# A change to a kernel

A Trainium2 kernel in raw Bass. Each change is traced through the code before it is run; then its result is given, and at the end why.

## The reference

~~~python
import numpy as np
import jax
import jax.numpy as jnp
def _softmax(x, axis=-1):
    return jax.nn.softmax(x, axis=axis)
def _gelu(x):
    return jax.nn.gelu(x, approximate=True)
def _silu(x):
    return jax.nn.silu(x)
def _sigmoid(x):
    return jax.nn.sigmoid(x)
def _layernorm(x, axis=-1, eps=1e-05):
    m = jnp.mean(x, axis=axis, keepdims=True)
    v = jnp.var(x, axis=axis, keepdims=True)
    return (x - m) / jnp.sqrt(v + eps)
def _scatter_add(tgt, idx, src, axis=0):
    return tgt.at[idx].add(src)
def _segment_sum(src, seg, n):
    return jax.ops.segment_sum(src, seg, n)
kernel_name = 'mk_conv_seq_d2_conv_nchw256_r2_a24d8c'
def setup_inputs(seed: int=0):
    np.random.seed(seed)
    _w = jnp.asarray
    def _rec_inputs():
        import jax
        import jax.numpy as jnp
        _gk = jax.random.key(seed)
        x = 7.22e-05 + 1 * jax.random.normal(jax.random.fold_in(_gk, 1), (8, 128, 32, 32), jnp.float32)
        return x
    x = _rec_inputs()
    def _L0_conv_setup():
        import jax, jax.numpy as jnp
        import numpy as np
        C = 128
        def _conv1x1(x, w, b):
            return jnp.einsum('oc,bchw->bohw', w, x) + b[None, :, None, None]
        key = jax.random.key(seed)
        ks = jax.random.split(key, 10)
        scale = 1.0 / np.sqrt(C)
        inp = {'x': jax.random.normal(ks[0], (8, C, 32, 32), dtype=jnp.float32), 'theta_w': jax.random.uniform(ks[1], (C, C), jnp.float32, -scale, scale), 'theta_b': jax.random.uniform(ks[2], (C,), jnp.float32, -scale, scale), 'phi_w': jax.random.uniform(ks[3], (C, C), jnp.float32, -scale, scale), 'phi_b': jax.random.uniform(ks[4], (C,), jnp.float32, -scale, scale), 'g_w': jax.random.uniform(ks[5], (C, C), jnp.float32, -scale, scale), 'g_b': jax.random.uniform(ks[6], (C,), jnp.float32, -scale, scale), 'wz_w': jax.random.uniform(ks[7], (C, C), jnp.float32, -scale, scale), 'wz_b': jax.random.uniform(ks[8], (C,), jnp.float32, -scale, scale), 'w': jnp.float32(0.5)}
        return inp
    _L0_conv_all = _L0_conv_setup()
    _L0_conv_in = {k: v for k, v in _L0_conv_all.items() if k in ('theta_w', 'theta_b', 'phi_w', 'phi_b', 'g_w', 'g_b', 'wz_w', 'wz_b', 'w')}
    del _L0_conv_all
    def _L1_conv_setup():
        import jax, jax.numpy as jnp
        import numpy as np
        B, C, H, W = (4, 128, 32, 32)
        CK = C // 8
        key = jax.random.key(seed)
        ks = jax.random.split(key, 9)
        s = 0.02
        return {'x': jax.random.normal(ks[0], (B, C, H, W), dtype=jnp.float32), 'Wq': jax.random.normal(ks[1], (CK, C), dtype=jnp.float32) * s, 'bq': jnp.zeros((CK,), dtype=jnp.float32), 'Wk': jax.random.normal(ks[2], (CK, C), dtype=jnp.float32) * s, 'bk': jnp.zeros((CK,), dtype=jnp.float32), 'Wv': jax.random.normal(ks[3], (C, C), dtype=jnp.float32) * s, 'bv': jnp.zeros((C,), dtype=jnp.float32), 'gamma': jnp.asarray(0.01, dtype=jnp.float32), 'Wf': jax.random.normal(ks[4], (C, 2 * C), dtype=jnp.float32) * s, 'bf': jnp.zeros((C,), dtype=jnp.float32)}
    _L1_conv_all = _L1_conv_setup()
    _L1_conv_in = {k: v for k, v in _L1_conv_all.items() if k in ('Wq', 'bq', 'Wk', 'bk', 'Wv', 'bv', 'gamma', 'Wf', 'bf')}
    del _L1_conv_all
    return {'x': x, 'L0_conv_theta_w': _L0_conv_in['theta_w'], 'L0_conv_theta_b': _L0_conv_in['theta_b'], 'L0_conv_phi_w': _L0_conv_in['phi_w'], 'L0_conv_phi_b': _L0_conv_in['phi_b'], 'L0_conv_g_w': _L0_conv_in['g_w'], 'L0_conv_g_b': _L0_conv_in['g_b'], 'L0_conv_wz_w': _L0_conv_in['wz_w'], 'L0_conv_wz_b': _L0_conv_in['wz_b'], 'L0_conv_w': _L0_conv_in['w'], 'L1_conv_Wq': _L1_conv_in['Wq'], 'L1_conv_bq': _L1_conv_in['bq'], 'L1_conv_Wk': _L1_conv_in['Wk'], 'L1_conv_bk': _L1_conv_in['bk'], 'L1_conv_Wv': _L1_conv_in['Wv'], 'L1_conv_bv': _L1_conv_in['bv'], 'L1_conv_gamma': _L1_conv_in['gamma'], 'L1_conv_Wf': _L1_conv_in['Wf'], 'L1_conv_bf': _L1_conv_in['bf']}
def reference(x, L0_conv_theta_w, L0_conv_theta_b, L0_conv_phi_w, L0_conv_phi_b, L0_conv_g_w, L0_conv_g_b, L0_conv_wz_w, L0_conv_wz_b, L0_conv_w, L1_conv_Wq, L1_conv_bq, L1_conv_Wk, L1_conv_bk, L1_conv_Wv, L1_conv_bv, L1_conv_gamma, L1_conv_Wf, L1_conv_bf):
    import jax
    import jax.numpy as jnp
    def _L0_conv_ref(x, theta_w, theta_b, phi_w, phi_b, g_w, g_b, wz_w, wz_b, w):
        import jax, jax.numpy as jnp
        import numpy as np
        C = 128
        def _conv1x1(x, w, b):
            return jnp.einsum('oc,bchw->bohw', w, x) + b[None, :, None, None]
        B, Ch, H, W = x.shape
        N = H * W
        theta = _conv1x1(x, theta_w, theta_b).reshape(B, Ch, N)
        phi = _conv1x1(x, phi_w, phi_b).reshape(B, Ch, N)
        g = _conv1x1(x, g_w, g_b).reshape(B, Ch, N)
        scores = jnp.einsum('bcn,bcm->bnm', theta, phi)
        attn = jax.nn.softmax(scores, axis=-1)
        y = jnp.einsum('bnm,bcm->bnc', attn, g)
        y = y.reshape(B, Ch, H, W)
        z = (1.0 - w) * x + w * _conv1x1(y, wz_w, wz_b)
        return z
    def _L1_conv_ref(x, Wq, bq, Wk, bk, Wv, bv, gamma, Wf, bf):
        import jax, jax.numpy as jnp
        import numpy as np
        B, C, H, W = (4, 128, 32, 32)
        CK = C // 8
        b, c, h, w = x.shape
        n = h * w
        xf = x.reshape(b, c, n)
        q = jnp.einsum('oc,bcn->bon', Wq, xf) + bq[None, :, None]
        k = jnp.einsum('oc,bcn->bon', Wk, xf) + bk[None, :, None]
        v = jnp.einsum('oc,bcn->bon', Wv, xf) + bv[None, :, None]
        d_k = q.shape[1]
        att = jnp.einsum('bdi,bdj->bij', q, k) / jnp.sqrt(jnp.asarray(d_k, x.dtype))
        att = jax.nn.softmax(att, axis=-1)
        out = jnp.einsum('bcj,bij->bci', v, att).reshape(b, c, h, w)
        out = gamma * out
        cat = jnp.concatenate([out, x], axis=1)
        fused = jnp.einsum('oc,bchw->bohw', Wf, cat) + bf[None, :, None, None]
        return fused
    def _gn(v, G=32, eps=1e-05):
        B_, C_, H_, W_ = v.shape
        g = v.reshape(B_, G, C_ // G, H_, W_)
        m = jnp.mean(g, axis=(2, 3, 4), keepdims=True)
        s = jnp.var(g, axis=(2, 3, 4), keepdims=True)
        return ((g - m) / jnp.sqrt(s + eps)).reshape(v.shape)
    def _ln_c(v, eps=1e-06):
        m = jnp.mean(v, axis=1, keepdims=True)
        s = jnp.var(v, axis=1, keepdims=True)
        return (v - m) / jnp.sqrt(s + eps)
    def _ln_t(v, eps=1e-05):
        m = jnp.mean(v, axis=-1, keepdims=True)
        s = jnp.var(v, axis=-1, keepdims=True)
        return (v - m) / jnp.sqrt(s + eps)
    def _to_tokens(v):
        B_, C_, H_, W_ = v.shape
        return v.reshape(B_, C_, H_ * W_).transpose(0, 2, 1)
    def _from_tokens(t, like):
        B_, C_, H_, W_ = like.shape
        return t.transpose(0, 2, 1).reshape(B_, C_, H_, W_)
    x = _L0_conv_ref(x, L0_conv_theta_w, L0_conv_theta_b, L0_conv_phi_w, L0_conv_phi_b, L0_conv_g_w, L0_conv_g_b, L0_conv_wz_w, L0_conv_wz_b, L0_conv_w)
    x = _L1_conv_ref(x, L1_conv_Wq, L1_conv_bq, L1_conv_Wk, L1_conv_bk, L1_conv_Wv, L1_conv_bv, L1_conv_gamma, L1_conv_Wf, L1_conv_bf)
    return x
_drawn_inputs = setup_inputs
def setup_inputs(seed=0):
    import zlib
    import numpy as np
    out = dict(_drawn_inputs(seed))
    spreads = {'L1_conv_bq': (0.0, 2.0),
     'L1_conv_bk': (0.0, 2.0),
     'L1_conv_bv': (0.0, 2.0),
     'L1_conv_bf': (0.0, 0.1)}
    factors = {'L0_conv_phi_b': 64.0, 'L1_conv_Wq': 64.0, 'L1_conv_Wk': 64.0, 'L1_conv_Wv': 64.0}
    for name, (base, spread) in spreads.items():
        noise = np.random.default_rng([zlib.crc32(name.encode()), seed]).standard_normal(out[name].shape)
        drawn = base * np.exp(spread * noise) if base else spread * noise
        out[name] = jnp.asarray(drawn.astype(out[name].dtype))
    for name, factor in factors.items():
        out[name] = (out[name] * factor).astype(out[name].dtype)
    return out
~~~

## The kernel

This version passes the check below. Parts that the changes do not touch are left out, as marked.

~~~python
from contextlib import ExitStack
import concourse.bass as bass
from concourse import mybir
B, C, N, CK = 8, 128, 1024, 16
P = 128
HALF = N // 2
TPB = HALF // P
KT = N // P
CPB = 4
ROW = 32
KROWS = 3 * ROW
BLOCKS = []
for _i in range(B + 2):
    if _i < B:
        BLOCKS.append((0, _i, 0))
    _between = [(1, _i - 2, 1)] if 0 <= _i - 2 else []
    _second = [(0, _i, 1)] if _i < B else []
    BLOCKS += _second + _between if _i == B - 1 else _between + _second
    if 0 <= _i - 1 < B:
        BLOCKS.append((1, _i - 1, 0))
UNITS = TPB * len(BLOCKS)
PERIOD = 16
LOOP_FROM, LOOP_TRIPS = 20, 5
LOOP_TO = LOOP_FROM + PERIOD * LOOP_TRIPS
LAST_STEP = UNITS + 5
def block_index(layer, b, h):
    return BLOCKS.index((layer, b, h))
def _schedule():
    at = {k: ([], []) for k in range(LAST_STEP)}
    def put(k, when, *groups):
        at[k][when].extend(groups)
    for n in range(4):
        put(n, 1, ("g", 0, n))
    put(4, 1, ("theta", 1, 0))
    put(5, 1, ("theta", 1, 1))
    put(6, 1, ("phi", 1, 0))
    put(7, 0, ("phi", 1, 1))
    put(8, 0, ("y", 0, 0))
    put(8, 1, ("setup", 0, 0))
    put(9, 1, ("z", 0, 0))
    put(10, 1, ("k", 0, 0))
    put(11, 0, ("q", 0, 0))
    put(11, 1, ("g", 1, 0))
    put(12, 0, ("y", 0, 1))
    put(12, 1, ("g", 1, 1))
    put(13, 0, ("g", 1, 2))
    put(13, 1, ("z", 0, 1))
    put(14, 0, ("f", 0, 0))
    put(14, 1, ("g", 1, 3))
    put(15, 0, ("v", 0, 0))
    put(15, 1, ("k", 0, 1))
    put(16, 0, ("v", 0, 1))
    put(16, 1, ("q", 0, 1))
    put(17, 0, ("theta", 2, 0))
    put(17, 1, ("v", 0, 2))
    put(18, 0, ("theta", 2, 1))
    put(18, 1, ("v", 0, 3))
    put(19, 0, ("phi", 2, 0))
    put(19, 1, ("phi", 2, 1))
    for i in range(2, B):
        k = LOOP_FROM + PERIOD * (i - 2)
        put(k, 0, ("y", i - 1, 0))
        put(k, 1, ("f", i - 2, 1))
        put(k + 1, 1, ("z", i - 1, 0))
        put(k + 2, 0, ("g", i, 0))
        put(k + 2, 1, ("y", i - 1, 1))
        put(k + 3, 0, ("g", i, 1))
        put(k + 3, 1, ("g", i, 2))
# ... lines 69 to 78 left out
        put(k + 10, 1, ("r", i - 2, 1))
        put(k + 11, 1, ("theta", i + 1, 0))
        put(k + 12, 0, ("theta", i + 1, 1))
        put(k + 13, 0, ("phi", i + 1, 0))
        put(k + 14, 0, ("phi", i + 1, 1))
        for n in range(4):
            put(k + 12 + n, 1, ("v", i - 1, n))
    t = LOOP_FROM + PERIOD * (B - 3)
    put(t + 7, 1, ("q", B - 2, 0))
    put(t + 8, 0, ("f", B - 2, 0))
    put(t + 8, 1, ("k", B - 2, 0))
    put(t + 9, 1, ("k", B - 2, 1))
    put(t + 10, 0, ("y", B - 1, 0))
    put(t + 11, 0, ("z", B - 1, 0))
    for n in range(4):
        put(t + 10 + n, 1, ("v", B - 2, n))
    put(t + 12, 0, ("f", B - 2, 1))
    put(t + 14, 0, ("y", B - 1, 1))
    put(t + 14, 1, ("q", B - 2, 1))
    put(t + 15, 0, ("z", B - 1, 1))
    put(t + 15, 1, ("k", B - 1, 0))
    put(t + 16, 0, ("r", B - 3, 1))
    put(t + 16, 1, ("k", B - 1, 1))
    put(t + 17, 0, ("f", B - 1, 0))
    put(t + 17, 1, ("q", B - 1, 0))
    for n in range(4):
        put(t + 18 + n, 1, ("v", B - 1, n))
    put(t + 19, 0, ("r", B - 2, 0))
    put(t + 20, 0, ("f", B - 1, 1))
    put(t + 22, 1, ("q", B - 1, 1))
    put(t + 23, 0, ("r", B - 2, 1))
    put(t + 27, 0, ("r", B - 1, 0))
    put(t + 30, 1, ("r", B - 1, 1))
    return at
SCHEDULE = _schedule()
ORDER = {}
for _k in range(LAST_STEP):
    for _g in SCHEDULE[_k][0] + SCHEDULE[_k][1]:
        ORDER[_g] = len(ORDER)
LOOP_GROUPS = sum(len(SCHEDULE[k][0] + SCHEDULE[k][1]) for k in range(LOOP_FROM))
GROUPS_PER_PERIOD = sum(len(SCHEDULE[k][0] + SCHEDULE[k][1]) for k in range(LOOP_FROM, LOOP_FROM + PERIOD))
HURRIED = {0: (6, 6, 7, 7), 1: (10, 10, 11, 11), 2: (16, 16, 17, 17), 30: (126, 126, 127, 127), 31: (128, 128, 130, 131)}
VALUE_STEPS = [HURRIED.get(gb, tuple(TPB * gb + 6 + c for c in range(CPB))) for gb in range(len(BLOCKS))]
SPLIT_X = {2: 1, 15: 2, **{LOOP_FROM + PERIOD * (i - 2) + 9: i + 1 for i in range(2, B - 1)}}
KEEP_X = {0: 0, 5: 1, **{LOOP_FROM + PERIOD * (i - 2) + 5: i for i in range(2, B)}}
LOAD_X = {0: 1, 6: 2, **{LOOP_FROM + PERIOD * (i - 2) + 7: i + 1 for i in range(2, B - 1)}}
WARM_UP = 9
W_THETA, W_PHI, W_G, W_Z, W_F2, W_F1, W_V, W_Q = range(0, 8 * P, P)
W_K = W_Q + CK
W_COLS = 7 * P + 2 * CK
SPLIT_COLS = 5 * P
def build(nc, x, weights_t, columns, qk_bias, g_bias, gates, out):
    f32, f32r = mybir.dt.float32, mybir.dt.float32r
    ALU, ACT, AX = mybir.AluOpType, mybir.ActivationFunctionType, mybir.AxisListType
    with ExitStack() as ctx:
        def sb(name, shape, dt=f32):
            return ctx.enter_context(nc.sbuf_tensor(name, shape, dt))
        def sem(name):
            return ctx.enter_context(nc.semaphore(name))
# ... lines 138 to 157 left out
        x_hi = sb("x_hi", [P, N], f32r)
        x_lo = sb("x_lo", [P, N], f32r)
        x_keep_0 = sb("x_keep_0", [P, N])
        x_keep = sb("x_keep", [P, N])
        theta_hi = sb("theta_hi", [P, N], f32r)
        theta_lo = sb("theta_lo", [P, N], f32r)
        phi_hi = sb("phi_hi", [P, N], f32r)
        phi_lo = sb("phi_lo", [P, N], f32r)
        proj_full = sb("proj_full", [P, 2, HALF])
        g_full = sb("g_full", [P, N])
        g_hi = sb("g_hi", [P, N], f32r)
        g_lo = sb("g_lo", [P, N], f32r)
        v_full = sb("v_full", [P, N])
        v_hi = sb("v_hi", [P, N], f32r)
        v_lo = sb("v_lo", [P, N], f32r)
        q_op = sb("q_op", [KROWS, N], f32r)
        k_op = sb("k_op", [KROWS, N], f32r)
        probs = sb("probs", [P, 2, N])
        pt_hi = sb("pt_hi", [P, 2, KT, HALF], f32r)
        pt_lo = sb("pt_lo", [P, 2, KT, HALF], f32r)
        neg_max = sb("neg_max", [P, 4])
        row_sum = sb("row_sum", [P, 4, TPB])
# ... lines 180 to 185 left out
        ut = sb("ut", [P, 2, HALF])
        y_full = sb("y_full", [P, HALF])
        y_hi = sb("y_hi", [P, HALF], f32r)
        y_lo = sb("y_lo", [P, HALF], f32r)
        z_full = sb("z_full", [P, HALF])
        z_hi = sb("z_hi", [P, N], f32r)
        z_lo = sb("z_lo", [P, N], f32r)
        f_part = sb("f_part", [P, N])
        o_sb = sb("o_sb", [P, N])
        def theta_of(b):
            return (v_hi, v_lo) if b == 0 else (theta_hi, theta_lo)
        def phi_of(b):
            return (z_hi, z_lo) if b == 0 else (phi_hi, phi_lo)
        def q_of(b):
            return {B - 2: theta_lo, B - 1: theta_hi}.get(b, q_op)
        def k_of(b):
            return {B - 2: phi_lo, B - 1: phi_hi}.get(b, k_op)
        def v_of(b):
            return {B - 2: (x_hi, x_lo), B - 1: (g_hi, g_lo)}.get(b, (v_hi, v_lo))
        def f_of(b):
            return x_keep_0 if b == B - 2 else f_part
        scores = ctx.enter_context(nc.psum_tensor("scores", [P, 2, N], f32))
        trans = ctx.enter_context(nc.psum_tensor("trans", [P, N], f32))
        accum = ctx.enter_context(nc.psum_tensor("accum", [P, HALF], f32))
        misc = ctx.enter_context(nc.psum_tensor("misc", [P, HALF], f32))
# ... lines 211 to 247 left out
        g_split = sem("g_split")
        v_split = sem("v_split")
# ... lines 250 to 253 left out
        def units(k, it):
            return k + 1 + PERIOD * it
        def banks(k, bank, it):
            return 2 * k + bank + 1 + 2 * PERIOD * it
        def blocks(gb, it):
            return gb + 1 + (PERIOD // TPB) * it
        def chunks(gb, c, it):
            return CPB * gb + c + 1 + PERIOD * it
        def groups(group, it):
            n = ORDER[group]
            if not isinstance(it, int) and n < LOOP_GROUPS:
                kind, b, h = group
                n = max(n, ORDER[kind, b + 1, h] - GROUPS_PER_PERIOD)
            return n + 1 + GROUPS_PER_PERIOD * it
        def halves(b, h, it, each=1):
            return each * (2 * b + h + 1) + 2 * each * it
        def ops(kind, b, h, it):
            before = [g for g in ORDER if g[0] in ("q", "k") and ORDER[g] <= ORDER[(kind, b, h)]]
            return len(before) + 4 * it
        def projection(kind, b, h, it):
            return 8 * b + 4 * (kind == "phi") + 2 * h + 2 + 8 * it
        def out_count(gb, it):
            return sum(1 for n in range(gb + 1) if BLOCKS[n][0] == 1) + 2 * it
        def cols(h):
            return slice(h * HALF, (h + 1) * HALF)
        def f(ap):
            return ap.bitcast(f32)
        def steps(engine, emit):
            for k in range(LOOP_FROM):
                emit(k, 0)
            with engine.Fori(0, LOOP_TRIPS) as it:
                for k in range(LOOP_FROM, LOOP_FROM + PERIOD):
                    emit(k, it)
            for k in range(LOOP_TO, LAST_STEP):
                emit(k, 0)
        def slot(gb):
            layer, _, h = BLOCKS[gb]
            return 2 * layer + h
        def last_of_slot(gb):
            layer, b, h = BLOCKS[gb]
            return block_index(layer, b - 1, h) if b else gb - PERIOD // TPB
        def drained_block(k):
            ended = [gb for gb in range(len(BLOCKS)) if VALUE_STEPS[gb][-1] == k - 1]
            return ended[0] if ended else None
        def value_quarter(kind, quarter):
            full = (g_full if kind == "g" else v_full)[:, :].rearrange("p (q n c) -> p q n c", q=4, n=2)
            main, cross = (misc[:, :].rearrange("p (n s c) -> p n s c", n=2, s=2)[:, :, s, :] for s in (0, 1))
            return full[:, quarter, :, :], main, cross
        def summed_block(k):
            gb, off = divmod(k - 5, TPB)
            return gb if off == 0 and 0 <= gb < len(BLOCKS) else None
        block = ctx.enter_context(nc.Block())
        @block.sync
        def _(sp):
            for h in range(2):
                sp.dma_start(x_raw[:, cols(h)], x[0, :, cols(h)]).then_inc(x_first[h], 16)
            sp.dma_start(col[:, :], columns).then_inc(small_loaded, 16)
            sp.dma_start(qk_b[:, :], qk_bias).then_inc(small_loaded, 16)
# ... lines 312 to 314 left out
            def emit(k, it):
                if k in LOAD_X:
                    b = LOAD_X[k]
                    sp.wait_ge(x_kept, b + it)
                    sp.dma_start(x_raw[:, :], x[b + it]).then_inc(x_loaded, 16)
                gb = drained_block(k)
                if gb is not None and BLOCKS[gb][0] == 1:
                    _, b, h = BLOCKS[gb]
                    sp.wait_ge(out_ready, out_count(gb, it))
                    sp.dma_start(out[b + it, :, cols(h)], o_sb[:, cols(h)]).then_inc(stored[h], 16)
            steps(sp, emit)
            for h in range(2):
                sp.wait_ge(stored[h], 16 * B)
        @block.tensor
        def _(pe):
            def three(dst, hi_l, lo_l, hi_r, lo_r):
                nc.tensor.matmul(dst, hi_l, hi_r, start=True, stop=False)
                nc.tensor.matmul(dst, hi_l, lo_r, start=False, stop=False)
                return nc.tensor.matmul(dst, lo_l, hi_r, start=False, stop=True)
            def unit_scores(k, it):
# ... lines 335 to 340 left out
                elif t == 0 and layer == 0:
                    pe.wait_ge(proj_split, projection("phi", b, 1, it))
                if t == 0 and layer == 1:
                    ops = [("q", b, h)] + [("k", b, 0), ("k", b, 1)]
                    pe.wait_ge(misc_drained, groups(max(ops, key=ORDER.get), it))
                for half in range(2):
                    if k == 0 and half == 1:
                        pe.wait_ge(proj_split, 8)
                    dst = scores[:, k % 2, cols(half)]
                    if layer == 0:
                        queries = slice(TPB * h + t, N, KT)
                        (t_hi, t_lo), (p_hi, p_lo) = theta_of(b), phi_of(b)
                        last = three(dst, t_hi[:, queries], t_lo[:, queries], p_hi[:, cols(half)], p_lo[:, cols(half)])
                    else:
                        q0 = h * HALF + t * P
                        last = nc.tensor.matmul(dst, q_of(b)[0:KROWS, q0:q0 + P], k_of(b)[0:KROWS, cols(half)],
                                                start=True, stop=True)
                last.then_inc(scores_ready, 1)
            def unit_transposes(k, it):
                pe.wait_ge(probs_ready, units(k, it))
                for bank in range(2):
                    if k >= 1:
                        pe.wait_ge(pt_lo_ready, banks(k - 1, bank, it))
                    for n in range(4 * bank, 4 * bank + 4):
                        last = nc.tensor.transpose(trans[:, n * P:(n + 1) * P], probs[:, k % 2, n * P:(n + 1) * P],
                                                   ident[:, :])
                    last.then_inc(trans_ready, 1)
            def value_chunk(gb, c, it):
                layer, b, h = BLOCKS[gb]
                hi, lo = (g_hi, g_lo) if layer == 0 else v_of(b)
                last_block = gb == len(BLOCKS) - 1
                if c == 0:
                    if not last_block:
                        pe.wait_ge(pt_lo_ready, banks(TPB * gb + TPB - 1, 1, it))
                    pe.wait_ge(g_split if layer == 0 else v_split, halves(b, 1, it, 2))
                    if gb:
                        pe.wait_ge(accum_drained, blocks(gb - 1, it))
                tiles, queries = range(2 * c, 2 * c + 2), slice(0, HALF)
                if last_block:
                    pair, part = divmod(c, 2)
                    if part == 0:
                        pe.wait_ge(pt_lo_ready, banks(TPB * gb + 2 * pair + 1, 1, it))
                    tiles, queries = range(4 * part, 4 * part + 4), slice(pair * 2 * P, (pair + 1) * 2 * P)
                dst = accum[:, queries]
                for n in tiles:
                    tile = slice(n * P, (n + 1) * P)
                    p_hi, p_lo = pt_hi[:, gb % 2, n, queries], pt_lo[:, gb % 2, n, queries]
                    nc.tensor.matmul(dst, hi[:, tile], p_hi, start=(n == 0), stop=False)
                    nc.tensor.matmul(dst, hi[:, tile], p_lo, start=False, stop=False)
                    last = nc.tensor.matmul(dst, lo[:, tile], p_hi, start=False, stop=(n == KT - 1))
                last.then_inc(pv_done, 1)
            def small(group, it):
                kind, b, h = group
                if ORDER[group]:
                    pe.wait_ge(misc_drained, ORDER[group] + GROUPS_PER_PERIOD * it)
                if kind in ("theta", "phi"):
                    w0 = W_THETA if kind == "theta" else W_PHI
                    pe.wait_ge(x_split, 2 * (b + 1) + 2 * it)
                    last = three(misc[:, :], w_hi[:, w0:w0 + P], w_lo[:, w0:w0 + P], x_hi[:, cols(h)], x_lo[:, cols(h)])
                elif kind in ("g", "v"):
# ... lines 401 to 403 left out
                    else:
                        pe.wait_ge(z_split, halves(b, h // 2, it, 2))
                        m_hi, m_lo, w = z_hi, z_lo, wv_parts[:, :, :]
                    for n in range(2):
# ... lines 408 to 415 left out
                elif kind == "z":
                    pe.wait_ge(y_split, halves(b, h, it, 2))
                    last = three(misc[:, :], w_hi[:, W_Z:W_Z + P], w_lo[:, W_Z:W_Z + P], y_hi[:, :], y_lo[:, :])
                elif kind in ("q", "k"):
                    i = 0 if kind == "q" else 1
                    pe.wait_ge(z_split, halves(b, h, it, 2))
                    last = three(misc[0:KROWS, :], wqk_hi[:, i, :], wqk_lo[:, i, :], z_hi[:, cols(h)], z_lo[:, cols(h)])
                elif kind == "f":
                    last = three(misc[:, :], w_hi[:, W_F2:W_F2 + P], w_lo[:, W_F2:W_F2 + P],
                                 z_hi[:, cols(h)], z_lo[:, cols(h)])
                elif kind == "r":
                    pe.wait_ge(diag_ready, 2 * out_count(block_index(1, b, h), it))
                    nc.tensor.matmul(misc[:, :], ones_r[:, :], diag_hi[:, :], start=True, stop=False)
# ... lines 429 to 440 left out
            for h in range(2):
                pe.wait_ge(x_split, h + 1)
                for i, w0 in enumerate((W_THETA, W_PHI)):
                    three(scores[:, i, cols(h)], w_hi[:, w0:w0 + P], w_lo[:, w0:w0 + P],
                          x_hi[:, cols(h)], x_lo[:, cols(h)]).then_inc(first_ready, 1)
            def emit(k, it):
                if 0 <= k < UNITS:
                    unit_scores(k, it)
                if k == 0:
                    pe.wait_ge(rest_split, 2)
                    pe.wait_ge(ident_ready, 2)
                if k == 10:
                    pe.wait_ge(wqk_split, 2)
                if k == 14:
                    pe.wait_ge(wv_split, 2)
                before, after = SCHEDULE[k]
                for group in before:
                    small(group, it)
                for gb in range(len(BLOCKS)):
                    for c in range(CPB):
                        if VALUE_STEPS[gb][c] == k:
                            value_chunk(gb, c, it)
                for group in after:
# ... lines 464 to 468 left out
        def _(act):
            act.dma_start(w_all[:, 0:2 * P], weights_t[:, 0:2 * P]).then_inc(weights_loaded, 16)
            act.wait_ge(consts_ready, 1)
            nc.scalar.activation(warm[:, :], ones[:, 0:1], ACT.Exp)
            for h in range(2):
                act.wait_ge(x_first[h], 16)
                nc.scalar.activation(x_hi[:, cols(h)], x_raw[:, cols(h)], ACT.Copy).then_inc(x_first_hi, 1)
            act.wait_ge(small_loaded, 64)
            for n, (h, i) in enumerate(((0, 0), (0, 1), (1, 0), (1, 1))):
                act.wait_ge(first_ready, n + 1)
                hi, _ = theta_of(0) if i == 0 else phi_of(0)
                nc.scalar.activation(hi[:, cols(h)], scores[:, i, cols(h)], ACT.Identity,
                                     bias=col[:, i:i + 1]).then_inc(first_hi, 1)
            def unit_exp(k, it):
                gb, t = divmod(k, TPB)
                act.wait_ge(max_ready, units(k, it))
                if k >= 2:
                    act.wait_ge(trans_ready, banks(k - 2, 1, it))
                if t == 0 and gb >= 5:
                    act.wait_ge(r_inv_ready, blocks(last_of_slot(gb), it))
                nc.scalar.activation(probs[:, k % 2, :], scores[:, k % 2, :], ACT.Exp, bias=neg_max[:, k % 4:k % 4 + 1],
                                     accum_out=row_sum[:, slot(gb), t:t + 1]).then_inc(probs_ready, 1)
            def unit_hi(k, it):
                gb, t = divmod(k, TPB)
                for bank in range(2):
                    act.wait_ge(trans_ready, banks(k, bank, it))
                    if t == 0 and bank == 0 and gb >= 2:
                        act.wait_ge(pv_done, chunks(gb - 2, CPB - 1, it))
                    nc.scalar.activation(pt_hi[:, gb % 2, 4 * bank:4 * bank + 4, t * P:(t + 1) * P],
                                         trans[:, cols(bank)].rearrange("p (n q) -> p n q", n=4),
                                         ACT.Copy).then_inc(pt_hi_ready, 1)
            def small(group, it):
                kind, b, h = group
                if kind not in ("theta", "phi", "v", "q", "k", "f", "r"):
                    return
                act.wait_ge(misc_ready, groups(group, it))
                if kind == "v":
                    quarter, main, _ = value_quarter(kind, h)
                    if b > 0 and h % 2 == 0:
                        act.wait_ge(v_split, halves(b - 1, h // 2, it, 2))
                    nc.scalar.activation(quarter, main, ACT.Copy).then_inc(v_copied, 1)
                    return
                if kind in ("theta", "phi"):
                    c = 0 if kind == "theta" else 1
                    if projection(kind, b, h, 0) > 4:
                        act.wait_ge(proj_split, projection(kind, b, h, it) - 4)
                    nc.scalar.activation(proj_full[:, h, :], misc[:, :], ACT.Identity,
                                         bias=col[:, c:c + 1]).then_inc(misc_drained, 1)
                elif kind in ("q", "k"):
                    dst, c = (q_of(b), 0) if kind == "q" else (k_of(b), 1)
                    nc.scalar.activation(dst[0:KROWS, cols(h)], misc[0:KROWS, :], ACT.Identity,
                                         bias=qk_b[0:KROWS, c:c + 1]).then_inc(op_hi_ready, 1)
                elif kind == "f":
                    if b > 0 and b != B - 2:
                        last = (1, b - 2 if b == B - 1 else b - 1, h)
                        act.wait_ge(out_ready, out_count(block_index(*last), it))
                    if (b, h) == (0, 0):
                        act.wait_ge(setup_done, 1)
                    nc.scalar.activation(f_of(b)[:, cols(h)], misc[:, :], ACT.Identity,
                                         bias=f_bias[:, :]).then_inc(misc_drained, 1)
                else:
                    nc.scalar.activation(r_rows[:, :], misc[:, :], ACT.Copy).then_inc(misc_drained, 1)
            def keep_x(b, it):
                act.wait_ge(x_split, 2 * b + 2 + 2 * it)
                if b >= 2:
                    act.wait_ge(misc_drained, groups(("z", b - 1, 1), it))
                dst = x_keep_0 if b == 0 else x_keep
                nc.scalar.activation(dst[:, :], x_raw[:, :], ACT.Identity, scale=keep[:, 0:1],
                                     bias=keep[:, 1:2]).then_inc(x_kept, 1)
            def emit(k, it):
                gb = drained_block(k)
                if gb is not None and BLOCKS[gb][0] == 0:
                    _, b, h = BLOCKS[gb]
                    act.wait_ge(pv_done, chunks(gb, CPB - 1, it))
                    if b > 0:
                        act.wait_ge(misc_ready, groups(("y", b - 1, h), it))
                    nc.scalar.activation(ut[:, h, :], accum[:, :], ACT.Copy).then_inc(accum_drained, 1)
                if 0 <= k - 2 < UNITS:
# ... lines 547 to 551 left out
                if k in KEEP_X:
                    if k == 0:
                        act.wait_ge(keep_made, 2)
                    keep_x(KEEP_X[k], it)
            steps(act, emit)
        @block.vector
        def _(dve):
# ... lines 559 to 590 left out
            def unit_max(k, it):
                dve.wait_ge(scores_ready, units(k, it))
                if k >= 4:
                    dve.wait_ge(probs_ready, units(k - 4, it))
                nc.vector.tensor_reduce(neg_max[:, k % 4:k % 4 + 1], scores[:, k % 2, :], AX.X, ALU.max,
                                        negate=True).then_inc(max_ready, 1)
            def unit_lo(k, it):
                gb, t = divmod(k, TPB)
                for bank in range(2):
                    dve.wait_ge(pt_hi_ready, banks(k, bank, it))
                    if t == 0 and bank == 0 and gb >= 2:
                        dve.wait_ge(pv_done, chunks(gb - 2, CPB - 1, it))
                    at = (slice(None), gb % 2, slice(4 * bank, 4 * bank + 4), slice(t * P, (t + 1) * P))
                    nc.vector.tensor_tensor(pt_lo[at], trans[:, cols(bank)].rearrange("p (n q) -> p n q", n=4),
                                            f(pt_hi[at]), ALU.subtract).then_inc(pt_lo_ready, 1)
            def small(group, it):
                kind, b, h = group
                if kind in ("theta", "phi", "f", "r"):
                    return
                if kind in ("q", "k"):
                    dve.wait_ge(op_hi_ready, ops(kind, b, h, it))
                    dst, c, r0 = (q_of(b), 0, ROW) if kind == "q" else (k_of(b), 1, 2 * ROW)
                    rows = slice(r0, r0 + ROW)
                    nc.vector.scalar_tensor_tensor(dst[rows, cols(h)], misc[rows, :], qk_b[rows, c:c + 1],
                                                   f(dst[rows, cols(h)]), ALU.add,
                                                   ALU.subtract).then_inc(misc_drained, 1)
                    return
                dve.wait_ge(misc_ready, groups(group, it))
                four = misc[:, :].rearrange("p (n c) -> p n c", n=4)
                if kind in ("g", "v"):
                    quarter, main, cross = value_quarter(kind, h)
                    if kind == "g":
                        if b > 0 and h % 2 == 0:
                            dve.wait_ge(g_split, halves(b - 1, h // 2, it, 2))
                        nc.vector.tensor_tensor(quarter, main, g_bias_rows[:, :].unsqueeze(1).broadcast_to([P, 2, P]),
                                                ALU.add).then_inc(g_biased, 1)
                        dve.wait_ge(g_biased, 4 * b + h + 1 + 4 * it)
                    else:
                        dve.wait_ge(v_copied, 4 * b + h + 1 + 4 * it)
                    nc.vector.tensor_tensor(quarter, cross, quarter, ALU.add).then_inc(misc_drained, 1)
                elif kind == "y":
                    if 2 * b + h:
                        dve.wait_ge(y_split, halves(b, h, it, 2) - 2)
                    gb = block_index(0, b, h)
                    dve.wait_ge(r_inv_ready, blocks(gb, it))
                    nc.vector.tensor_tensor(y_full[:, :].rearrange("p (n c) -> p n c", n=4), four,
                                            r_inv[:, slot(gb), :].unsqueeze(2).broadcast_to([P, 4, P]),
                                            ALU.mult).then_inc(misc_drained, 1)
                elif kind == "z":
                    if 2 * b + h:
                        dve.wait_ge(z_split, halves(b, h, it, 2) - 2)
                    dve.wait_ge(x_kept, b + 1 + it)
                    keep_of = x_keep_0 if b == 0 else x_keep
                    nc.vector.scalar_tensor_tensor(z_full[:, :], misc[:, :], gate[:, 0:1], keep_of[:, cols(h)],
                                                   ALU.mult, ALU.add).then_inc(misc_drained, 1)
                else:
# ... lines 647 to 685 left out
        def _(pool):
            nc.gpsimd.memset(zero[:, :], 0.0).then_inc(zero_ready, 1)
            nc.gpsimd.memset(ident[:, :], 0.0).then_inc(ident_ready, 1)
            pool.wait_ge(zero_ready, 1)
            def round_to(hi, full):
                return nc.gpsimd.tensor_tensor(hi, full, zero[:, :].broadcast_to([P, full.shape[1]]), ALU.add)
            def split_x(b, it):
                pool.wait_ge(x_loaded, 16 * b + 16 * it)
                pool.wait_ge(misc_ready, groups(("g", b - 1, 3), it))
                round_to(x_hi[:, :], x_raw[:, :]).then_inc(x_split, 1)
                pool.wait_ge(x_split, 2 * b + 1 + 2 * it)
                nc.gpsimd.tensor_tensor(x_lo[:, :], x_raw[:, :], f(x_hi[:, :]), ALU.subtract).then_inc(x_split, 1)
            def parts(full, hi, lo, done, count):
                round_to(hi, full).then_inc(done, 1)
                pool.wait_ge(done, count - 1)
                nc.gpsimd.tensor_tensor(lo, full, f(hi), ALU.subtract).then_inc(done, 1)
            def small(group, it):
                kind, b, h = group
                if kind not in ("theta", "phi", "g", "v", "y", "z"):
                    return
                if kind in ("g", "v"):
                    if h % 2 == 0:
                        return
                    h = h // 2
                pool.wait_ge(misc_drained, groups(group, it))
                if kind in ("theta", "phi"):
                    hi, lo = (theta_hi, theta_lo) if kind == "theta" else (phi_hi, phi_lo)
                    parts(proj_full[:, h, :], hi[:, cols(h)], lo[:, cols(h)], proj_split, projection(kind, b, h, it))
                    return
                if kind == "g":
                    if b > 0:
                        pool.wait_ge(pv_done, chunks(block_index(0, b - 1, 1), CPB - 1, it))
                    parts(g_full[:, cols(h)], g_hi[:, cols(h)], g_lo[:, cols(h)], g_split, halves(b, h, it, 2))
                elif kind == "v":
                    if b > 0 and b != B - 2:
                        last = (0, b, 1) if b == B - 1 else (1, b - 1, 1)
                        pool.wait_ge(pv_done, chunks(block_index(*last), CPB - 1, it))
                    hi, lo = v_of(b)
                    parts(v_full[:, cols(h)], hi[:, cols(h)], lo[:, cols(h)], v_split, halves(b, h, it, 2))
                elif kind == "y":
                    if 2 * b + h:
                        last = ("z", b, 0) if h else ("z", b - 1, 1)
                        pool.wait_ge(misc_ready, groups(last, it))
                    parts(y_full[:, :], y_hi[:, :], y_lo[:, :], y_split, halves(b, h, it, 2))
                else:
                    if b > 0:
                        readers = [(kind, b - 1, h) for kind in ("q", "k", "f")] + [("v", b - 1, 2 * h + 1)]
                        last = max(readers, key=ORDER.get)
                        pool.wait_ge(misc_ready, groups(last, it))
                    parts(z_full[:, :], z_hi[:, cols(h)], z_lo[:, cols(h)], z_split, halves(b, h, it, 2))
            def emit(k, it):
                if k in SPLIT_X:
                    split_x(SPLIT_X[k], it)
                gb = summed_block(k - 1)
                if gb is not None and BLOCKS[gb][0] == 1:
                    _, b, h = BLOCKS[gb]
                    n = out_count(gb, 0)
# ... lines 743 to 768 left out
def kernel(x, L0_conv_theta_w, L0_conv_theta_b, L0_conv_phi_w, L0_conv_phi_b, L0_conv_g_w, L0_conv_g_b,
# ... lines 770 to 774 left out
    def a(v):
        return np.asarray(v)
# ... lines 777 to 793 left out
    args = [nc.dram_tensor(f"{name}_dram", v.shape, mybir.dt.from_np(v.dtype), kind="ExternalInput").ap()
            for name, v in arrays.items()]
    out = nc.dram_tensor("out_dram", (B, C, N), mybir.dt.float32, kind="ExternalOutput").ap()
# ... lines 797 to 800 left out
~~~

## The check

Each version is built for the chip and then run in the instruction-level simulator with its race detector on. The run must end, and the outputs must be finite and agree with the reference within bounds. A version can fail by a data race, a semaphore race, a deadlock, NaN or inf, wrong values, a read of memory that it has not written, or a refusal by the build. The simulator fills memory that was never written with NaN and refuses most reads of bytes that still belong to an earlier tile.

## Change 1, to the kernel above

~~~diff
--- before.py
+++ after.py
@@ -31,32 +31,32 @@
         at[k][when].extend(groups)
     for n in range(4):
         put(n, 1, ("g", 0, n))
-    put(4, 1, ("theta", 1, 0))
+    put(5, 0, ("theta", 1, 0))
     put(5, 1, ("theta", 1, 1))
     put(6, 1, ("phi", 1, 0))
     put(7, 0, ("phi", 1, 1))
     put(8, 0, ("y", 0, 0))
-    put(8, 1, ("setup", 0, 0))
-    put(9, 1, ("z", 0, 0))
-    put(10, 1, ("k", 0, 0))
-    put(11, 0, ("q", 0, 0))
-    put(11, 1, ("g", 1, 0))
+    put(8, 1, ("g", 1, 0))
+    put(9, 0, ("g", 1, 1))
+    put(9, 1, ("setup", 0, 0))
+    put(10, 0, ("z", 0, 0))
+    put(10, 1, ("g", 1, 2))
+    put(11, 0, ("g", 1, 3))
+    put(11, 1, ("k", 0, 0))
     put(12, 0, ("y", 0, 1))
-    put(12, 1, ("g", 1, 1))
-    put(13, 0, ("g", 1, 2))
+    put(12, 1, ("q", 0, 0))
+    put(13, 0, ("f", 0, 0))
     put(13, 1, ("z", 0, 1))
-    put(14, 0, ("f", 0, 0))
-    put(14, 1, ("g", 1, 3))
-    put(15, 0, ("v", 0, 0))
+    put(14, 0, ("v", 0, 0))
+    put(14, 1, ("v", 0, 1))
     put(15, 1, ("k", 0, 1))
-    put(16, 0, ("v", 0, 1))
+    put(16, 0, ("theta", 2, 0))
     put(16, 1, ("q", 0, 1))
-    put(17, 0, ("theta", 2, 0))
+    put(17, 0, ("theta", 2, 1))
     put(17, 1, ("v", 0, 2))
-    put(18, 0, ("theta", 2, 1))
+    put(18, 0, ("phi", 2, 0))
     put(18, 1, ("v", 0, 3))
-    put(19, 0, ("phi", 2, 0))
-    put(19, 1, ("phi", 2, 1))
+    put(19, 0, ("phi", 2, 1))
     for i in range(2, B):
         k = LOOP_FROM + PERIOD * (i - 2)
         put(k, 0, ("y", i - 1, 0))
@@ -95,19 +95,19 @@
     put(t + 12, 0, ("f", B - 2, 1))
     put(t + 14, 0, ("y", B - 1, 1))
     put(t + 14, 1, ("q", B - 2, 1))
-    put(t + 15, 0, ("z", B - 1, 1))
+    put(t + 15, 0, ("r", B - 3, 1))
     put(t + 15, 1, ("k", B - 1, 0))
-    put(t + 16, 0, ("r", B - 3, 1))
-    put(t + 16, 1, ("k", B - 1, 1))
+    put(t + 16, 0, ("z", B - 1, 1))
+    put(t + 16, 1, ("q", B - 1, 0))
     put(t + 17, 0, ("f", B - 1, 0))
-    put(t + 17, 1, ("q", B - 1, 0))
+    put(t + 17, 1, ("k", B - 1, 1))
     for n in range(4):
         put(t + 18 + n, 1, ("v", B - 1, n))
-    put(t + 19, 0, ("r", B - 2, 0))
+    put(t + 19, 1, ("r", B - 2, 0))
     put(t + 20, 0, ("f", B - 1, 1))
     put(t + 22, 1, ("q", B - 1, 1))
-    put(t + 23, 0, ("r", B - 2, 1))
-    put(t + 27, 0, ("r", B - 1, 0))
+    put(t + 23, 1, ("r", B - 2, 1))
+    put(t + 27, 1, ("r", B - 1, 0))
     put(t + 30, 1, ("r", B - 1, 1))
     return at
 SCHEDULE = _schedule()
@@ -117,9 +117,9 @@
         ORDER[_g] = len(ORDER)
 LOOP_GROUPS = sum(len(SCHEDULE[k][0] + SCHEDULE[k][1]) for k in range(LOOP_FROM))
 GROUPS_PER_PERIOD = sum(len(SCHEDULE[k][0] + SCHEDULE[k][1]) for k in range(LOOP_FROM, LOOP_FROM + PERIOD))
-HURRIED = {0: (6, 6, 7, 7), 1: (10, 10, 11, 11), 2: (16, 16, 17, 17), 30: (126, 126, 127, 127), 31: (128, 128, 130, 131)}
+HURRIED = {0: (6, 6, 7, 7), 1: (10, 10, 11, 11), 30: (126, 126, 127, 127), 31: (128, 128, 130, 131)}
 VALUE_STEPS = [HURRIED.get(gb, tuple(TPB * gb + 6 + c for c in range(CPB))) for gb in range(len(BLOCKS))]
-SPLIT_X = {2: 1, 15: 2, **{LOOP_FROM + PERIOD * (i - 2) + 9: i + 1 for i in range(2, B - 1)}}
+SPLIT_X = {3: 1, 12: 2, **{LOOP_FROM + PERIOD * (i - 2) + 9: i + 1 for i in range(2, B - 1)}}
 KEEP_X = {0: 0, 5: 1, **{LOOP_FROM + PERIOD * (i - 2) + 5: i for i in range(2, B)}}
 LOAD_X = {0: 1, 6: 2, **{LOOP_FROM + PERIOD * (i - 2) + 7: i + 1 for i in range(2, B - 1)}}
 WARM_UP = 9
@@ -164,10 +164,9 @@
         phi_hi = sb("phi_hi", [P, N], f32r)
         phi_lo = sb("phi_lo", [P, N], f32r)
         proj_full = sb("proj_full", [P, 2, HALF])
-        g_full = sb("g_full", [P, N])
+        values_full = sb("values_full", [P, N])
         g_hi = sb("g_hi", [P, N], f32r)
         g_lo = sb("g_lo", [P, N], f32r)
-        v_full = sb("v_full", [P, N])
         v_hi = sb("v_hi", [P, N], f32r)
         v_lo = sb("v_lo", [P, N], f32r)
         q_op = sb("q_op", [KROWS, N], f32r)
@@ -192,10 +191,14 @@
         z_lo = sb("z_lo", [P, N], f32r)
         f_part = sb("f_part", [P, N])
         o_sb = sb("o_sb", [P, N])
+        g_hi_1 = sb("g_hi_1", [P, N], f32r)
+        g_lo_1 = sb("g_lo_1", [P, N], f32r)
         def theta_of(b):
             return (v_hi, v_lo) if b == 0 else (theta_hi, theta_lo)
         def phi_of(b):
             return (z_hi, z_lo) if b == 0 else (phi_hi, phi_lo)
+        def g_of(b):
+            return (g_hi_1, g_lo_1) if b == 1 else (g_hi, g_lo)
         def q_of(b):
             return {B - 2: theta_lo, B - 1: theta_hi}.get(b, q_op)
         def k_of(b):
@@ -295,8 +298,17 @@
         def drained_block(k):
             ended = [gb for gb in range(len(BLOCKS)) if VALUE_STEPS[gb][-1] == k - 1]
             return ended[0] if ended else None
-        def value_quarter(kind, quarter):
-            full = (g_full if kind == "g" else v_full)[:, :].rearrange("p (q n c) -> p q n c", q=4, n=2)
+        def quarter_free(engine, kind, b, h, it):
+            if kind == "g" and b == 1:
+                engine.wait_ge(g_split, halves(0, h, it, 2))
+            elif kind == "g" and b > 1:
+                engine.wait_ge(v_split, halves(b - 2, h, it, 2))
+            elif kind == "v" and b < B - 1:
+                engine.wait_ge(g_split, halves(b + 1, h, it, 2))
+            elif kind == "v":
+                engine.wait_ge(v_split, halves(b - 1, h, it, 2))
+        def value_quarter(quarter):
+            full = values_full[:, :].rearrange("p (q n c) -> p q n c", q=4, n=2)
             main, cross = (misc[:, :].rearrange("p (n s c) -> p n s c", n=2, s=2)[:, :, s, :] for s in (0, 1))
             return full[:, quarter, :, :], main, cross
         def summed_block(k):
@@ -367,7 +379,7 @@
                     last.then_inc(trans_ready, 1)
             def value_chunk(gb, c, it):
                 layer, b, h = BLOCKS[gb]
-                hi, lo = (g_hi, g_lo) if layer == 0 else v_of(b)
+                hi, lo = g_of(b) if layer == 0 else v_of(b)
                 last_block = gb == len(BLOCKS) - 1
                 if c == 0:
                     if not last_block:
@@ -503,9 +515,9 @@
                     return
                 act.wait_ge(misc_ready, groups(group, it))
                 if kind == "v":
-                    quarter, main, _ = value_quarter(kind, h)
-                    if b > 0 and h % 2 == 0:
-                        act.wait_ge(v_split, halves(b - 1, h // 2, it, 2))
+                    quarter, main, _ = value_quarter(h)
+                    if h % 2 == 0:
+                        quarter_free(act, kind, b, h // 2, it)
                     nc.scalar.activation(quarter, main, ACT.Copy).then_inc(v_copied, 1)
                     return
                 if kind in ("theta", "phi"):
@@ -618,10 +630,10 @@
                 dve.wait_ge(misc_ready, groups(group, it))
                 four = misc[:, :].rearrange("p (n c) -> p n c", n=4)
                 if kind in ("g", "v"):
-                    quarter, main, cross = value_quarter(kind, h)
+                    quarter, main, cross = value_quarter(h)
                     if kind == "g":
-                        if b > 0 and h % 2 == 0:
-                            dve.wait_ge(g_split, halves(b - 1, h // 2, it, 2))
+                        if h % 2 == 0:
+                            quarter_free(dve, kind, b, h // 2, it)
                         nc.vector.tensor_tensor(quarter, main, g_bias_rows[:, :].unsqueeze(1).broadcast_to([P, 2, P]),
                                                 ALU.add).then_inc(g_biased, 1)
                         dve.wait_ge(g_biased, 4 * b + h + 1 + 4 * it)
@@ -713,15 +725,16 @@
                     parts(proj_full[:, h, :], hi[:, cols(h)], lo[:, cols(h)], proj_split, projection(kind, b, h, it))
                     return
                 if kind == "g":
-                    if b > 0:
+                    if b > 1:
                         pool.wait_ge(pv_done, chunks(block_index(0, b - 1, 1), CPB - 1, it))
-                    parts(g_full[:, cols(h)], g_hi[:, cols(h)], g_lo[:, cols(h)], g_split, halves(b, h, it, 2))
+                    hi, lo = g_of(b)
+                    parts(values_full[:, cols(h)], hi[:, cols(h)], lo[:, cols(h)], g_split, halves(b, h, it, 2))
                 elif kind == "v":
                     if b > 0 and b != B - 2:
                         last = (0, b, 1) if b == B - 1 else (1, b - 1, 1)
                         pool.wait_ge(pv_done, chunks(block_index(*last), CPB - 1, it))
                     hi, lo = v_of(b)
-                    parts(v_full[:, cols(h)], hi[:, cols(h)], lo[:, cols(h)], v_split, halves(b, h, it, 2))
+                    parts(values_full[:, cols(h)], hi[:, cols(h)], lo[:, cols(h)], v_split, halves(b, h, it, 2))
                 elif kind == "y":
                     if 2 * b + h:
                         last = ("z", b, 0) if h else ("z", b - 1, 1)
~~~

### Trace

1. The diff, hunk by hunk.
 - Schedule head: groups of steps 4 to 19 move. The early order becomes g(0) 0-3, theta/phi(1) 4-7, y00 8, g10 9, g11 10, setup 11, z00 12, g12 13, g13 14, k00 15, y01 16, q00 17, f00 18, z01 19, v00 20, v01 21, k01 22, theta20 23, q01 24, theta21 25, v02 26, phi20 27, v03 28, phi21 29.
 - Schedule tail: r(5,1), z(7,1), q(7,0), k(7,1), r(6,0), r(6,1), r(7,0) move.
 - `HURRIED` loses block 2; `SPLIT_X` goes from 2 and 15 to 3 and 12.
 - `g_full` and `v_full` become one `values_full`, guarded by the new `quarter_free` on `g_split` and `v_split`.
 - New `g_hi_1`, `g_lo_1`, chosen by `g_of(b)` for b == 1, in `value_chunk` and in the Pool split; the Pool `pv_done` wait for g now starts at b > 1.

2. Counts. The head still holds 30 groups, so `LOOP_GROUPS` is 30. The q/k order k00, q00, k01, q01 is unchanged, so `ops` gives 1, 2, 3, 4. At the tail `ops`, `groups` and the `misc` handoff are computed from `ORDER`, so they follow the swap of q(7,0) and k(7,1). Space: 4 KiB removed and 8 KiB added per partition; the full total cannot be formed from the printed declarations.

3. Does moving split_x(1) to step 3 starve theta(1,0)? It waits `x_loaded` 16 and `misc_ready` 4. That load needs `x_kept` 1, from ACT step 0; g(0,3) is issued at PE step 3 and its `misc` handoff needs only DVE drains. Theta(1,0) at step 5 waits `x_split` 4. The supply chain does not pass through theta. For split_x(2) at step 12, `misc_ready` 15 means g(1,3), the last reader of batch 1 in `x_hi`, has finished; `x_kept` 2 protects `x_raw` before load 2. Both close.

4. Can theta(2,0), now at step 16, overwrite operands of batch 1? Block (0,1,1) is units 12-15. PE emits `unit_scores(16)` before the group, so unit 15 was issued earlier; the Trainium skill's tensor page says matmuls complete in program order. Pool writes `theta_hi` only after `misc_drained` of that group. Closed. Likewise z00 and v01 overwrite the aliases of phi and theta of batch 0 after units 0-7.

5. Is `values_full` safe? Each half sees g0, g1, v0, g2, v1, and so on.
 - g(1,h) waits `g_split` 2(h+1): 2, then 4.
 - v(0,h) waits `halves(1,h,0,2)`: 6, then 8.
 - g(2,h) waits `v_split` 2, then 4.
 - A middle trip, it=2, handles g(4): `halves(0,h,2,2)` is 10 or 12, which is v(2) split.
 - v(6) waits g(7): 30 or 32. v(7) waits v(6): `v_split` 26 or 28.
 Each count is the second Pool read of the previous tenant, and each producer stands earlier in `ORDER`. The odd quarter follows the even one on its engine after that wait. The fill is ACT or DVE for `main`, then DVE for `cross`, joined by `v_copied` or `g_biased`. No race and no cycle here.

6. Block 2 now runs chunks at 14, 15, 16, 17. Its first chunk waits `banks(11,1)`, `g_split` 8 and `accum_drained` 2. g13 is issued at step 11, and its split needs no later PE work. ACT still drains at 18 (`VALUE_STEPS[gb][-1] == k - 1`). Closed.

7. Is `g_of(b)` right wherever it is emitted? `BLOCKS` begins (0,0,0), (0,0,1), (0,1,0), (0,1,1), (1,0,0), so block 3 is (0,1,1). It is not in `HURRIED`, so `TPB * gb + 6 + c` gives steps 18, 19, 20, 21. `LOOP_FROM` is 20, and `with engine.Fori(0, LOOP_TRIPS) as it:` emits steps 20-35 once, with b fixed in Python and only the semaphore counts depending on `it`. Hence chunks 2 and 3 of block 3 are in the loop body with `g_of(1)`, that is `g_hi_1` and `g_lo_1`, on all five trips.

8. By trip:
 - it=0: the block is (0,1,1), and `g_hi_1` holds g of batch 1. Correct.
 - it=1: steps 36 and 37 stand for block 7, (0,2,1). Its chunks 0 and 1 were emitted at steps 34 and 35 from block 7 with `g_of(2)`, thus `g_hi`. Chunks 2 and 3, tiles 4-7, read `g_hi_1`, still batch 1.
 - it=4: block 19, (0,5,1), takes the same mixture.
 - Tail: block 23, (0,6,1), has chunks 2 and 3 at steps 100 and 101, outside the loop, with `g_of(6)`. Correct.
 Before the change both cases named `g_hi`, so the baked b did not matter.

9. Does something stop these stale reads first? Pool writes `g_hi_1` only for b == 1, before the loop; in the loop it handles g with b = 2 in Python and writes `g_hi`. The stale buffer is initialised and never rewritten, so neither a race nor NaN follows. The `pv_done` counts are unchanged, so nothing hangs. The loop's g write waits for block 3's last chunk on the first trip, which is merely strict.

10. Size of the error: in batches 2-5, second half of the layer 0 rows, the keys of tiles 4-7 are weighted against another batch's g. The result enters z through `wz` with w = 0.5, then q, k, v and the output. g values of independent inputs differ by their own magnitude, far beyond rounding.

11. Tail r moves: `r_rows` is rewritten by ACT for r(6,0) after PE step 119, while value_chunk(28,0) at 118 waits `accum_drained` of block 27. r(6,1) at 123 and r(7,0) at 127 follow the corresponding waits at 122 and 126. The instruction that increments `accum_drained` in layer 1 is left out, as are the setup lines f(0,0) depends on; no fault is shown in either.

12. Weighing: `values_full` and the early moves close by printed waits. The mismatch of `g_of(1)` inside the loop is certain on every schedule and leaves finite data. The forecast is a completed run with wrong values, starting with batch 2.

Verdict before the run: it gives wrong values (chance of passing: 3 in 100).

### Result

The version gave wrong values.

~~~text
output 0 (8, 128, 32, 32): relative error 8.325e-02 (under 2e-2 is asked for); farthest at (5, 89, 26, 4): -0.03860685974359512 for -0.18544811010360718
~~~

## Trying a fix

Steps 7 and 8 found it. The farthest element of output 0, at (5, 89, 26, 4), is -0.0386 for -0.1854; batch 5 is the it=4 trip, where block 19 takes tiles 4-7 from `g_hi_1`. A repair can give chunks 2 and 3 of block 3 the buffer later batches use.

~~~diff
--- before.py
+++ after.py
@@ -192,12 +192,12 @@
         f_part = sb("f_part", [P, N])
         o_sb = sb("o_sb", [P, N])
-        g_hi_1 = sb("g_hi_1", [P, N], f32r)
-        g_lo_1 = sb("g_lo_1", [P, N], f32r)
+        g_hi_1 = sb("g_hi_1", [P, HALF], f32r)
+        g_lo_1 = sb("g_lo_1", [P, HALF], f32r)
         def theta_of(b):
             return (v_hi, v_lo) if b == 0 else (theta_hi, theta_lo)
         def phi_of(b):
             return (z_hi, z_lo) if b == 0 else (phi_hi, phi_lo)
-        def g_of(b):
-            return (g_hi_1, g_lo_1) if b == 1 else (g_hi, g_lo)
+        def g_of(b, h):
+            return (g_hi_1, g_lo_1) if (b, h) == (1, 0) else (g_hi, g_lo)
         def q_of(b):
             return {B - 2: theta_lo, B - 1: theta_hi}.get(b, q_op)
@@ -380,5 +380,5 @@
             def value_chunk(gb, c, it):
                 layer, b, h = BLOCKS[gb]
-                hi, lo = g_of(b) if layer == 0 else v_of(b)
+                hi, lo = g_of(b, c // 2) if layer == 0 else v_of(b)
                 last_block = gb == len(BLOCKS) - 1
                 if c == 0:
@@ -726,7 +726,7 @@
                     return
                 if kind == "g":
-                    if b > 1:
+                    if b > 1 or (b, h) == (1, 1):
                         pool.wait_ge(pv_done, chunks(block_index(0, b - 1, 1), CPB - 1, it))
-                    hi, lo = g_of(b)
+                    hi, lo = g_of(b, h)
                     parts(values_full[:, cols(h)], hi[:, cols(h)], lo[:, cols(h)], g_split, halves(b, h, it, 2))
                 elif kind == "v":
~~~

Tiles 0-3 of batch 1 are read only at steps 14, 15, 18 and 19, before the loop; tiles 4-7 now lie in `g_hi`, right for every trip. Pool's second split of g(1) waits `pv_done` 8, reached at step 11 without that split, and block 2 waits `g_split` 8 at step 14, so no cycle appears. Buffers shrink by 4 KiB. What remains is a fault in left-out lines hidden by the wrong values. Chance of passing: 89 in 100.

The patched version passed the check.

The pass confirms that chunks 2 and 3 of block 3 now name the pair that later trips fill, which cures the fault. It was not run on a chip. The early split of g(1) stays for half 0; the overlap of half 1 with block 1's reads is given up, since that split waits `pv_done` 8. The `[P, HALF]` size was not tested alone. The printed code shows no other place to mend.

## Why change 1 failed

- **Rule.** It comes from the code: a buffer name chosen by b in Python must be the same for every batch that one instruction of the loop body serves.
- **Before.** Layer 0 always named `(g_hi, g_lo)`, so the fixed b did no harm.
- **Chip.** The instruction names the wrong buffer, so a chip would be harmed too; not run.

The trace in hindsight. The forecast was right, and by the real cause. Steps 7 and 8 decided it. One clause of step 7 is too wide: besides the semaphore counts, the DRAM slices `x[b + it]` and `out[b + it, :, cols(h)]` also depend on `it`. The SBUF names do not, so its conclusion stands. Step 10 misplaces the wrong rows when it says "second half of the layer 0 rows": `queries = slice(TPB * h + t, N, KT)` gives a block with h = 1 the rows whose number modulo 8 is 4 to 7. That is half of the rows, but not the last 512, and the forecast does not depend on which rows they are.

The result settles step 9: the stale read ended in wrong values, with no race or NaN reported. The message does not show batches 2 to 4 separately. The patched version's pass supports step 5 on the `values_full` waits and step 11 on the tail, neither of which the repair alters. It also brought out no fault from the doubts of step 11, the layer 1 increment of `accum_drained` and the setup. The space total that step 2 left open was no obstacle: the failing version was already built and run.

To carry over. When a change gives one batch its own buffer in a kernel whose loop body is emitted once, list every step that names the buffer, late value chunks included, and check that none falls inside the loop where later trips stand for other batches.
